# A change to a kernel

A Trainium2 kernel in raw Bass. Each change is traced through the code before it is run; then its result is given, and at the end why.

## The inputs

From the reference program:

~~~python
kernel_name = 'mk_gnn_ffn_d2_gnn_r16_4bb171'
~~~

The reference program's inputs, by name, type and shape:

~~~text
x: float32 [6250, 256]
src: int32 [100000]
dst: int32 [100000]
edge_attr_4: float32 [100000, 4]
edge_weight: float32 [100000]
L0_gnn_W1: float32 [256, 512]
L0_gnn_b1: float32 [512]
L0_gnn_W2: float32 [512, 256]
L0_gnn_b2: float32 [256]
L0_ffn_router_w: float32 [8, 256]
L0_ffn_w1: float32 [8, 256, 256]
L0_ffn_b1: float32 [8, 256]
L0_ffn_w2: float32 [8, 256, 256]
L0_ffn_b2: float32 [8, 256]
L1_gnn_mlp_w: float32 [5, 512, 256]
L1_gnn_mlp_b: float32 [5, 256]
L1_gnn_ew1: float32 [5, 1, 128]
L1_gnn_ew2: float32 [5, 3, 128]
L1_gnn_bn_g: float32 [5, 256]
L1_gnn_bn_b: float32 [5, 256]
L1_ffn_W_gat: float32 [256, 16]
L1_ffn_att_src: float32 [4, 4]
L1_ffn_att_dst: float32 [4, 4]
L1_ffn_b_gat: float32 [16]
L1_ffn_ln_gamma: float32 [16]
L1_ffn_ln_beta: float32 [16]
L1_ffn_W1: float32 [4, 256, 512]
L1_ffn_b1: float32 [4, 512]
L1_ffn_W2: float32 [4, 512, 256]
L1_ffn_b2: float32 [4, 256]
L1_ffn_edge_index: int32 [2, 65536]
~~~

## The kernel

This version passes the check below. Parts that the changes do not touch are left out, as marked.

~~~python
from contextlib import ExitStack
import concourse.bass as bass
# ... lines 3 to 8 stand in the diff
ds = bass.ds
P = 128
N, D = 6250, 256
NT = -(-N // P)
# ... lines 13 to 19 left out
NG = NT // GT
GW = GT * P
HW = GW // 2
U = 4
S = 4
SU = S * U
AHEAD = SU - U
V = 8
LAYERS = 5
HEADS, XD = 4, 4
HX = HEADS * XD
# ... lines 31 to 34 left out
START = 1
TW = D + 4
AW = HEADS + HX
# ... lines 38 to 40 left out
NC1 = chunks_of(E1)
# ... lines 42 to 44 left out
class Chain:
    def __init__(self, eng, sem, base=0):
        self.eng, self.sem, self.n = eng, sem, base
    def __call__(self, ins, wait=True):
        self.n = self.n + 1
        ins.then_inc(self.sem, 1)
        if wait:
            self.eng.wait_ge(self.sem, START + self.n)
def hold(eng):
    eng.nop(nofuse=True)
class Shared:
    pass
class Space:
    def __init__(self, nc, ctx, sems, name):
        self.nc, self.ctx, self.sems, self.name = nc, ctx, sems, name
    def sb(self, name, shape, dt=F32):
        return self.ctx.enter_context(self.nc.sbuf_tensor(f"{self.name}_{name}", shape, dt))[:]
    def ps(self, name, shape):
        return self.ctx.enter_context(self.nc.psum_tensor(f"{self.name}_{name}", shape, F32))[:]
    def sem(self, name, dma=False, pool_dma=False):
        handle = self.nc.alloc_semaphore(f"{self.name}_{name}")
        if not pool_dma:
            self.sems.append(handle)
        if not (dma or pool_dma):
            self.nc.sync.sem_inc(handle, START)
        return handle
class Sort:
# ... lines 72 to 92 stand in the diff
        link(nc.vector.tensor_scalar(self.tmp_i, self.key, 7, None, ALU.arith_shift_right))
        link(nc.vector.tensor_copy(self.win, self.tmp_i))
        link(nc.vector.tensor_scalar(self.tmp_j, self.key, P - 1, None, ALU.bitwise_and))
# ... lines 96 to 128 stand in the diff
        nc.vector.tensor_scalar(self.after, sh.chunkrow[0:NT, 0:self.nchunks], self.endcol[:, 0:1], None,
                                ALU.is_ge).then_inc(self.after_done, 1)
        for n, b in enumerate(range(0, self.nchunks, 512)):
            m = min(512, self.nchunks - b)
            dve.wait_ge(self.winsum, START + n + 1)
            nc.vector.tensor_scalar(self.cw[:, b:b + m], self.cwps[:, b:b + m], float(NT - 1), None,
# ... lines 135 to 146 stand in the diff
        for b in range(0, self.nchunks, 512):
            m = min(512, self.nchunks - b)
            nc.tensor.matmul(self.cwps[:, b:b + m], sh.ones[0:NT, 0:1], self.after[:, b:b + m], start=True,
                             stop=True).then_inc(self.winsum, 1)
class Scatter:
    def __init__(self, sp, parts, T, nchunks, row, rec, table, words):
        self.parts, self.T, self.row, self.rec, self.table, self.words = parts, T, row, rec, table, words
        self.sets = T // (2 * V)
        self.rest = T - self.sets * 2 * V
# ... lines 156 to 159 left out
    def pool(self, nc, pool, begin, count, first):
# ... lines 161 to 163 left out
        with pool.Fori(1 if first else 0, count) as i:
            for h in range(2):
                k = begin + i
                pool.wait_ge(self.written[h], k * (16 * V))
                self._send(nc, pool, h, (k * 2 + h) * V, V, k * 4 + (h * 2 + 2))
    def pool_rest(self, nc, pool):
        if self.rest:
            pool.wait_ge(self.written[0], self.sets * 16 * V)
            self._send(nc, pool, 0, self.sets * 2 * V, self.rest, self.sets * 4 + 2)
        pool.wait_ge(self.written[0], self.sets * 16 * V + 16 * self.rest)
        pool.wait_ge(self.written[1], self.sets * 16 * V)
    def _send(self, nc, pool, h, t, n, ready):
        p, w = self.parts, self.words
        flat = self.rec.rearrange("p t w -> p (t w)")
        nc.gpsimd.tensor_copy(self.at[h][0:p, 0:n], self.row[:, ds(t, n)]).then_inc(self.ready, 1)
# ... lines 179 to 191 left out
class Gather:
    def __init__(self, sp, nchunks, edges, words, table, width, tracked=True, place=True):
# ... lines 194 to 197 left out
        self.ready = [sp.sem(f"ready{s}") for s in range(S)]
        self.here = [sp.sem(f"here{s}", pool_dma=True) for s in range(S)]
        self.used = sp.sem("used") if tracked else None
    def act_set(self, nc, act, it, i, s):
        act.wait_ge(self.used, START + it * SU + s * U)
        nodes = self.edges[:, ds(i * SU + s * U, U), 0].bitcast(I32)
        nc.scalar.copy(self.idx[s], nodes).then_inc(self.ready[s], 1)
    def pool_set(self, nc, pool, it, s):
        pool.wait_ge(self.ready[s], START + it + 1)
# ... lines 207 to 211 left out
class Aggregate:
    def __init__(self, sp, sh, g, edges, cw, agg, weighted, agge=None, place=True):
        self.sh, self.g, self.edges, self.cw, self.agg, self.weighted, self.agge = sh, g, edges, cw, agg, weighted, agge
        self.hot = [sp.sb(f"hot{s}", [P, U, P]) for s in range(S)] if place else None
        self.hot_ready = sp.sem("hot_ready")
        self.bank = [sp.ps(f"bank{u}", [P, 512]) for u in range(U)]
# ... lines 218 to 223 stand in the diff
            for s in range(S):
                if s + 1 < S:
                    self._matrices(nc, dve, it0 + i, i, s + 1, edge_terms)
                elif not last:
                    self._matrices(nc, dve, it0 + i + 1, i + 1, 0, edge_terms)
# ... lines 229 to 233 left out
    def _matrices(self, nc, dve, it, i, s, edge_terms):
        dve.wait_ge(self.g.used, START + it * SU + s * U)
# ... lines 236 to 244 left out
        if edge_terms:
            dve.wait_ge(self.g.here[s], it * (16 * U) + 16 * U)
            ins = nc.vector.tensor_tensor(self.attr[s], self.edges[:, ds(i * SU + s * U, U), 2:6],
                                          self.g.rows[s][:, :, D:D + 1].to_broadcast([P, U, 4]), ALU.mult)
        ins.then_inc(self.hot_ready, 1)
    def _sums(self, nc, dve, it, i, s, edge_terms):
        for u, w in enumerate(windows_of(nc, mybir.EngineType.DVE, self.cw, i * SU + s * U, U)):
            dve.wait_ge(self.g.used, START + it * SU + (s * U + u + 1 + AHEAD))
# ... lines 253 to 267 stand in the diff
            if edge_terms:
                ins = nc.tensor.matmul(self.bank[u][0:4, D:D + P], self.attr[s][:, u, :], self.hot[s][:, u, :],
                                       start=True, stop=True)
            ins.then_inc(self.g.used, 1)
def group_rows(table, g):
    return table[ds(g * GW, GW), :].rearrange("(t p) d -> p t d", p=P)
class Ffn:
    def __init__(self, sp, sh, tok, E, HB, w1, b1, w2, b2, func, share, base, out):
        self.sh, self.tok, self.E, self.HB, self.func, self.share = sh, tok, E, HB, func, share
# ... lines 277 to 289 left out
        self.base_here, self.link, self.stored = sp.sem("base_here", dma=True), sp.sem("link"), sp.sem("stored")
# ... lines 291 to 300 left out
    def sp(self, nc, sp):
# ... lines 302 to 313 left out
        whole, rest = rows // P, rows % P
# ... lines 315 to 317 left out
        if rest:
            sp.dma_start(self.out[at + whole * P:at + rows, :], self.acc[0:rest, whole, :]).then_inc(self.stored, 16)
        sp.wait_ge(self.stored, START + NG * 16 + (16 if rest else 0))
# ... lines 321 to 382 left out
class Norm:
    def __init__(self, sp, sh, src, normed=None, both=None, tok=None, head=None, head_out=None, add=None,
                 summed=None):
        self.sh, self.src, self.normed, self.both, self.tok = sh, src, normed, both, tok
        self.head, self.head_out, self.add, self.summed = head, head_out, add, summed
# ... lines 388 to 392 left out
        self.here, self.link, self.stored = sp.sem("here", dma=True), sp.sem("link"), sp.sem("stored")
        self.var_done, self.root_done = sp.sem("var_done"), sp.sem("root_done")
        self.turned, self.xn_done, self.out_done = sp.sem("turned"), sp.sem("xn_done"), sp.sem("out_done")
# ... lines 396 to 402 left out
            self.prod = sp.ps("prod", [P, 512])
# ... lines 404 to 429 left out
    PER = 3
# ... lines 431 to 518 left out
class Degree:
    COLS = 16
    def __init__(self, sp, sh, win, place, out):
        self.sh, self.win, self.place, self.out = sh, win, place, out
        self.pairs = E1T // (2 * self.COLS)
        bf = mybir.dt.bfloat16
# ... lines 525 to 527 left out
        bank = sp.ps("bank", [P, 512])
        self.deg, self.col = bank[0:NT, 0:P], bank[:, P:P + NT]
        self.made, self.link = sp.sem("made"), sp.sem("link")
        self.counted = sp.sem("counted")
        self.some_done, self.root_done = sp.sem("some_done"), sp.sem("root_done")
        self.dinv_done, self.turned = sp.sem("dinv_done"), sp.sem("turned")
        self.stored = sp.sem("stored", dma=True)
    def dve(self, nc, dve):
        sh, n = self.sh, self.COLS
# ... lines 537 to 548 left out
        link = Chain(dve, self.link)
# ... lines 550 to 579 left out
class Layers:
    TILES = NP // HW
    LAST = N - (NP // HW - 1) * HW
    def __init__(self, sp, sh, scat, edges, cw, table, mlp_w, mlp_b, ew1, ew2, bn_g, bn_b):
        self.sh, self.scat, self.d, self.table = sh, scat, (mlp_w, mlp_b, ew1, ew2, bn_g, bn_b), table
# ... lines 585 to 587 left out
        both = FB * GW
# ... lines 589 to 594 left out
        self.a.hot = [hots[:, s * U * P:(s + 1) * U * P].rearrange("p (u n) -> p u n", u=U) for s in range(S)]
# ... lines 596 to 599 left out
        self.rstd, self.part = sp.sb("rstd", [P, FB]), sp.sb("part", [P, FB])
        self.turn = [sp.ps(f"turn{j}", [P, 512]) for j in range(2)]
        self.edge = sp.ps("edge", [P, 2, 512])
        self.link, self.var_done, self.root_done = sp.sem("link"), sp.sem("var_done"), sp.sem("root_done")
        self.loaded, self.w_here = sp.sem("loaded", dma=True), sp.sem("w_here", dma=True)
        self.normed, self.back = sp.sem("normed"), sp.sem("back")
        self.turned = sp.sem("turned")
# ... lines 607 to 620 left out
    def sp(self, nc, sp):
        mlp_w, mlp_b, ew1, ew2, bn_g, bn_b = self.d
        for to, src in ((self.b, mlp_b), (self.bn_g, bn_g), (self.bn_b, bn_b)):
            sp.dma_start(to, src.rearrange("l (f p) -> p (l f)", p=P),
                         allow_slow_non_contiguous=True).then_inc(self.loaded, 16)
        def layer(l, first):
# ... lines 627 to 631 left out
            with sp.Fori(0, NG) as g:
                it = l * NG + g
                for n, (t0, t1) in enumerate(self.PARTS):
                    for j in range(2):
                        sp.wait_ge(self.row_done[j], START + it * (4 - j) + (t1 + 1 - j) // 2)
# ... lines 637 to 641 left out
    def act(self, nc, act):
        sh = self.sh
        act.wait_ge(self.loaded, 48)
        nc.scalar.sem_inc(self.relu_done, 1)
        def layer(l, first):
            act.wait_ge(self.bn_ready, START + l + 1)
            hold(act)
            def group(g, j):
                it = l * NG + g
                func = ACT.Identity if first else ACT.Relu
                act.wait_ge(self.turned, START + it * GT)
# ... lines 653 to 678 left out
    def pool(self, nc, pool):
        def layer(l, first):
# ... lines 681 to 692 left out
            per = self.scat.sets // LAYERS
            self.scat.pool(nc, pool, l * per, per, first)
        self.each(pool, layer)
        self.scat.pool_rest(nc, pool)
# ... lines 697 to 702 stand in the diff
            def group(g, j):
                it = l * NG + g
                pe.wait_ge(self.normed, START + it + 1)
                for t in range(GT):
                    b = t % 2
                    pe.wait_ge(self.row_done[b], START + it * (4 - b) + t // 2)
# ... lines 709 to 711 left out
                    ins.then_inc(self.turned, 1)
            self.groups(pe, group)
            if not first:
                pe.wait_ge(self.relu_done, START + l * self.TILES + 1)
            hold(pe)
            with pe.Fori(0, self.g.turns) as i:
# ... lines 718 to 724 stand in the diff
            hold(pe)
            def edge(m):
                it = l * self.TILES + m
                pe.wait_ge(self.edge_used, START + it)
# ... lines 729 to 732 left out
            def mix(m, j):
                it = l * self.TILES + m
                pe.wait_ge(self.full_done, START + it + 1)
                pe.wait_ge(self.relu_done, START + it)
# ... lines 737 to 751 left out
    PER = 5
    def dve(self, nc, dve):
        sh = self.sh
# ... lines 755 to 758 left out
        nc.vector.sem_inc(self.bn_ready, 1)
        dve.wait_ge(self.loaded, 48)
        before = link0.n
        def layer(l, first):
            with dve.Fori(0, NG) as g:
                it = l * NG + g
                for n, (t0, t1) in enumerate(self.PARTS):
                    dve.wait_ge(self.stored[n], START + it * 16)
                    nc.vector.tensor_copy(self.rows[:, t0:t1, D:TW], sh.dinv_col[:, ds(g * GT + t0, t1 - t0)].rearrange(
                        "p (t o) -> p t o", o=1).to_broadcast([P, t1 - t0, TW - D]))
                    for t in range(t0, t1):
                        dve.wait_ge(self.turned, START + it * GT + (t + 1 + GT))
                        nc.vector.tensor_scalar(self.rows[:, t, 0:D], self.turn[t % 2][:, 0:D],
                                                sh.dinv_col[:, ds(g * GT + t, 1)], None,
                                                ALU.mult).then_inc(self.row_done[t % 2], 1)
# ... lines 774 to 778 left out
            for b in range(U):
                dve.wait_ge(self.a.added[b], START + (l + 1) * (NC1 // U))
            hold(dve)
            def full(m, j):
                it = l * self.TILES + m
                dve.wait_ge(self.edge_done, START + it + 1)
# ... lines 785 to 818 left out
            nc.vector.tensor_tensor(sh.shift, self.bn_b[:, ds(l * FB, FB)], self.part,
                                    ALU.subtract).then_inc(self.bn_ready, 1)
# ... lines 821 to 829 left out
class Shares:
    def __init__(self, sp, v, E, all_first, share):
        self.v, self.E, self.all_first, self.share = v, E, all_first, share
        self.rank, self.cmp, self.ex = (sp.sb(n, [P, NT, E]) for n in ("rank", "cmp", "ex"))
        self.most, self.total = sp.sb("most", [P, NT]), sp.sb("total", [P, NT])
        self.low_done, self.ex_done = sp.sem("gate_low"), sp.sem("gate_ex")
    def dve(self, nc, dve, link):
# ... lines 837 to 839 left out
        nc.vector.tensor_tensor(self.ex, self.v, wide(self.most), ALU.subtract).then_inc(self.low_done, 1)
        dve.wait_ge(self.ex_done, START + 1)
# ... lines 842 to 851 left out
    def act(self, nc, act):
        act.wait_ge(self.low_done, START + 1)
        nc.scalar.activation(self.ex, self.ex, ACT.Exp).then_inc(self.ex_done, 1)
class Attention:
    def __init__(self, sp, sh, h16, table, edges, cw, share, d):
        self.sh, self.h16, self.table, self.edges, self.cw, self.d = sh, h16, table, edges, cw, d
        self.share = share
        self.g = Gather(sp, NC2, edges, RD, table, AW, tracked=False)
        self.turns, self.pairs = NC2 // SU, NC2 // (2 * V)
        self.all = sh.agg.rearrange("p f n -> p (f n)")[:, 0:NC2 * AW].rearrange("p (c w) -> p c w", w=AW)
        self.att = sp.sb("att", [P, 5, HX])
        self.row = sp.sb("row", [P, NT, AW])
        self.prod = sp.sb("prod", [P, NT, HX])
# ... lines 865 to 887 stand in the diff
        self.var_done, self.root_done = sp.sem("var_done"), sp.sem("root_done")
        self.gate = Shares(sp, sp.sb("scores", [P, NT, XD]), XD, False, share)
    def sp(self, nc, sp):
        for n, src in enumerate(self.d):
# ... lines 892 to 894 left out
        sp.dma_start(self.table.rearrange("(t p) w -> p t w", p=P), self.row).then_inc(self.stored, 16)
# ... lines 896 to 901 left out
    def act(self, nc, act):
        sh = self.sh
        nodes = lambda c: self.edges[:, ds(c, U), 0].bitcast(I32)
        for s in range(S):
            nc.scalar.copy(self.g.idx[s], nodes(s * U)).then_inc(self.g.ready[s], 1)
        with act.Fori(0, self.turns) as i:
            for s in range(S):
# ... lines 909 to 911 left out
                nc.scalar.copy(self.all[:, ds(c, U), :], self.g.rows[s]).then_inc(self.kept, 1)
                act.wait_ge(self.spread, START + i * S + (s + 1))
                for u in range(U):
                    for a in range(HEADS):
                        ins = nc.scalar.activation(self.diag[s][:, u, a, :], sh.ident, ACT.Copy,
                                                   scale=self.g.rows[s][:, u, a:a + 1])
                ins.then_inc(self.diag_done, 1)
# ... lines 919 to 926 stand in the diff
            if not last:
                keep_turned(k + 1, 1 - h)
        keep_turned(0, 0)
        self.steps(act, step)
# ... lines 931 to 939 left out
    def pe(self, nc, pe):
        sh = self.sh
        nc.tensor.sem_inc(self.spread, S)
        with pe.Fori(0, self.turns) as i:
            for s in range(S):
                pe.wait_ge(self.diag_done, START + i * S + (s + 1))
                pe.wait_ge(self.cold_ready, START + i * S + (s + 1))
                pe.wait_ge(self.reduced, START + i * S + (s + 1))
                for u in range(U):
                    bank = self.banks[s % 2][:, u, :]
                    nc.tensor.matmul(bank, sh.ones, self.diag[s][:, u].rearrange("p a n -> p (a n)"), start=True,
                                     stop=False)
                    ins = nc.tensor.matmul(bank, self.cold[s][:, u, :], self.off.rearrange("p a n -> p (a n)"),
                                           start=False, stop=True)
                ins.then_inc(self.spread, 1)
        def look_up(k, h):
# ... lines 956 to 976 stand in the diff
                look_up(k + 1, 1 - h)
            pay(k, h)
        pe.wait_ge(self.reduced, START + self.turns * S + 2)
        look_up(0, 0)
        self.steps(pe, step)
    def dve(self, nc, dve):
        sh = self.sh
        link = Chain(dve, self.link)
# ... lines 985 to 987 left out
        for n, to in ((0, self.row[:, :, 0:HEADS]), (1, self.node[:, :, 0:HEADS])):
            link(nc.vector.tensor_tensor(self.prod, self.h16, across(n), ALU.mult))
            link(nc.vector.tensor_reduce(to, by_head(self.prod), AX.X, ALU.add))
        nc.vector.tensor_copy(self.row[:, :, HEADS:AW], self.h16).then_inc(self.rows_ready, 1)
# ... lines 992 to 995 left out
        nc.vector.sem_inc(self.reduced, 2)
# ... lines 997 to 1003 left out
        def largest(i, last):
            for s in range(S):
# ... lines 1006 to 1009 left out
                dve.wait_ge(self.spread, START + k + (1 + S))
# ... lines 1011 to 1014 left out
                for u, w in enumerate(windows):
                    dve.wait_ge(self.maxed, START + c + u)
                    to = self.top[:, ds(w, 1), :]
                    nc.vector.tensor_tensor(to, to, red[:, u:u + 1, :], ALU.max).then_inc(self.maxed, 1)
        matrices(0, 0, 0)
        with dve.Fori(0, self.turns - 1) as i:
            largest(i, False)
        largest(self.turns - 1, True)
        dve.wait_ge(self.maxed, START + NC2)
# ... lines 1024 to 1029 stand in the diff
            if not isinstance(k, int) or k:
                dve.wait_ge(self.paid, START + k - 1)
                hold(dve)
            for u in range(V):
# ... lines 1034 to 1046 stand in the diff
            dve.wait_ge(self.nodes_done, START + k + 1)
            dve.wait_ge(self.ex_done, START + k)
            hold(dve)
            nc.vector.tensor_tensor(self.z, rows[:, :, 0:HEADS], pn[:, :, 0:HEADS], ALU.add).then_inc(self.z_done, 1)
            dve.wait_ge(self.z_done, START + k * 3 + 1)
            nc.vector.scalar_tensor_tensor(self.z2, self.z, 0.2, self.z, ALU.mult, ALU.max).then_inc(self.z_done, 1)
            dve.wait_ge(self.z_done, START + k * 3 + 2)
# ... lines 1054 to 1066 stand in the diff
        with dve.Fori(1, self.pairs - 1) as i:
            for h in range(2):
# ... lines 1069 to 1075 stand in the diff
        link(nc.vector.reciprocal(self.low, den))
        wide = self.low.rearrange("p t (a o) -> p t a o", o=1).to_broadcast([P, NT, HEADS, XD])
        link(nc.vector.tensor_tensor(by_head(self.prod), by_head(out), wide, ALU.mult))
        link(nc.vector.tensor_tensor(self.prod, self.prod, across(2), ALU.add))
# ... lines 1080 to 1086 left out
        nc.vector.tensor_scalar(mean, mean, 1.0 / HX, LN_EPS, ALU.mult, ALU.add).then_inc(self.var_done, 1)
# ... lines 1088 to 1095 left out
class AddTurned:
    def __init__(self, sp, sh, table):
        self.sh, self.table = sh, table
# ... lines 1099 to 1101 left out
        self.turned = [sp.sem(f"turned{j}") for j in range(2)]
        self.added = [sp.sem(f"added{j}") for j in range(2)]
# ... lines 1104 to 1108 left out
    def sp(self, nc, sp):
        def load(t, j, n):
            sp.wait_ge(self.turned[j], START + n)
# ... lines 1112 to 1114 left out
    def pe(self, nc, pe):
        def turn(t, j, n):
            pe.wait_ge(self.here[j], n * 16 + 16)
            pe.wait_ge(self.added[j], START + n)
# ... lines 1119 to 1121 left out
            ins.then_inc(self.turned[j], 1)
        self.tiles(pe, turn)
    def dve(self, nc, dve):
        def add(t, j, n):
            dve.wait_ge(self.turned[j], START + n + 1)
            to = self.sh.agg[:, :, ds(t * P, P)]
            nc.vector.tensor_tensor(to, to, self.turn[j][:, 0:D].rearrange("p (f n) -> p f n", f=FB),
                                    ALU.add).then_inc(self.added[j], 1)
        self.tiles(dve, add)
def program(nc, x, src, dst, edge_attr_4, edge_weight, L0_gnn_W1, L0_gnn_b1, L0_gnn_W2, L0_gnn_b2, L0_ffn_router_w,
# ... lines 1132 to 1141 left out
    with ExitStack() as whole:
        sb = lambda name, shape, dt=F32: whole.enter_context(nc.sbuf_tensor(name, shape, dt))[:]
        sh = Shared()
        rows = sb("rows", [P, NP])
        cwC, cwD = rows[32:33, 0:NC1].bitcast(I32), rows[64:65, 0:NC2].bitcast(I32)
        sh.agge = rows[0:4, :]
        sh.h, sh.agg = sb("h", [P, FB, NP]), sb("agg", [P, FB, NP])
        sh.ident, sh.iota, sh.ones, sh.below = (sb(n, [P, P]) for n in ("ident", "iota", "ones", "below"))
        sh.wincol = sb("wincol", [P, NT])
        sh.scale, sh.shift, sh.dinv_col = sb("scale", [P, FB]), sb("shift", [P, FB]), sb("dinv_col", [P, NT])
        def cut(whole_tile):
            flat, at = whole_tile.rearrange("p f n -> p (f n)"), [0]
            def take(parts, *shape):
                n = 1
                for d in shape:
                    n *= d
                piece = flat[0:parts, at[0]:at[0] + n]
                at[0] += n
                return piece if len(shape) == 1 else piece.rearrange("p (t w) -> p t w", w=shape[1])
            return take
# ... lines 1162 to 1170 left out
        sh.chunkrow = take(P, NC1)
# ... lines 1172 to 1334 left out
        def dense(space, ffn, pool_part=None, ones=None):
            with nc.Block() as block:
# ... lines 1337 to 1347 left out
                def _(dve):
                    if ones is not None:
                        tile, done = ones
# ... lines 1351 to 1357 left out
        def first_ffn(space):
# ... lines 1359 to 1361 left out
            row = lambda a: a.rearrange("(o m) -> o m", o=1)
# ... lines 1363 to 1365 left out
                  (share, sp_.sem("done")))
        def first_mixture(space):
            sp_ = space("mix")
            share = sp_.sb("share", [P, NT, XB])
            with ExitStack() as part:
# ... lines 1371 to 1375 left out
                head_here, link, done = q.sem("head_here", dma=True), q.sem("link"), q.sem("done")
# ... lines 1377 to 1526 left out
~~~

## The check

Each version is built for the chip and then run in the instruction-level simulator with its race detector on. The run must end, and the outputs must be finite and agree with the reference within bounds. A version can fail by a data race, a semaphore race, a deadlock, NaN or inf, wrong values, a read of memory that it has not written, or a refusal by the build. The simulator fills memory that was never written with NaN and refuses most reads of bytes that still belong to an earlier tile. The race detector takes semaphore waits and drains, with what follows from them, as order. Queue order serves between TensorE's matmuls and transposes, except in the row-tile case below; on another engine it does not order a compute instruction's write after an earlier compute instruction's read, whatever the distance. It also counts as data races, when nothing orders them, two engines on one PSUM bank and 32-partition quadrant, reads included; two matmuls from different row tiles of one tiling mode into one bank and quadrant; and two Pool instructions in which different Q7 cores both read or both write the same 16 partitions, the cores being counted from each operand's start partition. A wait on an engine's compute instruction covers its earlier compute instructions. Most reads of SBUF or PSUM bytes last written under another tensor's name are refused, padding included.

## Change 1, to the kernel above

~~~diff
--- before.py
+++ after.py
@@ -3,6 +3,7 @@
 from concourse import mybir
 F32 = mybir.dt.float32
 I32 = mybir.dt.int32
+BF16 = mybir.dt.bfloat16
 ALU = mybir.AluOpType
 ACT = mybir.ActivationFunctionType
 AX = mybir.AxisListType
@@ -72,21 +73,22 @@
     def __init__(self, sp, sh, parts, T, nchunks, key, rec, row, cw):
         self.sh, self.parts, self.T, self.nchunks = sh, parts, T, nchunks
         self.key, self.rec, self.row, self.cw = key, rec, row, cw
-        self.tmp_i, self.tmp_j = sp.sb("tmp_i", [parts, T], I32), sp.sb("tmp_j", [parts, T], I32)
-        self.win, self.mask = sp.sb("win", [parts, T]), sp.sb("mask", [parts, T])
-        self.rank, self.pos = sp.sb("rank", [parts, T]), sp.sb("pos", [parts, T])
-        self.count = sp.sb("count", [parts, 1])
-        self.start, self.endcol = sp.sb("start", [P, 1]), sp.sb("endcol", [NT, 1])
-        self.ends = sp.sb("ends", [P, NT + 1])
-        self.len_i, self.len_j = sp.sb("len_i", [P, 1], I32), sp.sb("len_j", [P, 1], I32)
-        self.len_f = sp.sb("len_f", [P, 1])
+        self.win, self.pos = sp.sb("win", [parts, T]), sp.sb("pos", [parts, T])
+        self.mask = [sp.sb(f"mask{j}", [parts, T]) for j in range(2)]
+        self.rank = [sp.sb(f"rank{j}", [parts, T]) for j in range(2)]
+        self.tmp_i, self.tmp_j = self.mask[1].bitcast(I32), self.rank[1].bitcast(I32)
+        self.count, self.start = sp.sb("count", [parts, NT]), sp.sb("start", [P, NT])
+        self.endcol, self.ends = sp.sb("endcol", [NT, 1]), sp.sb("ends", [P, NT + 1])
+        self.len_i, self.len_j = sp.sb("len_i", [P, NT], I32), sp.sb("len_j", [P, NT], I32)
+        self.len_f = sp.sb("len_f", [P, NT])
         self.after = sp.sb("after", [NT, nchunks])
         self.sums = sp.ps("sums", [P, 512])
-        self.endps = self.sums[0:NT, 64:65]
+        self.earlier, self.all = self.sums[:, 0:NT], self.sums[:, 64:64 + NT]
+        self.endps = self.sums[0:NT, 128:129]
         self.cwps = sp.ps("cwps", [P, 1024])[0:1, :]
+        self.counted, self.ends_done = sp.sem("counted"), sp.sem("ends_done")
         self.link, self.summed, self.turned = sp.sem("link"), sp.sem("summed"), sp.sem("turned")
         self.after_done, self.winsum, self.rows_done = sp.sem("after_done"), sp.sem("winsum"), sp.sem("rows_done")
-    BEFORE, PER = 6, 8
     def dve(self, nc, dve):
         sh, parts = self.sh, self.parts
         link = Chain(dve, self.link)
@@ -96,33 +98,55 @@
         link(nc.vector.tensor_copy(self.rec[:, :, 1], self.tmp_j))
         link(nc.vector.memset(self.pos, 0.0))
         link(nc.vector.memset(self.ends[:, 0:1], 0.0))
-        before, per = self.BEFORE, self.PER
-        assert link.n == before
-        with dve.Fori(0, NT) as w:
-            link = Chain(dve, self.link, w * per + before)
-            link(nc.vector.tensor_scalar(self.mask, self.win, sh.wincol[0:parts, ds(w, 1)], 0.0, ALU.is_equal,
-                                         ALU.add, accum_out=self.count))
-            dve.wait_ge(self.summed, START + w + 1)
-            link(nc.vector.tensor_tensor(self.start[0:parts, :], self.sums[0:parts, 0:1],
-                                         self.ends[0:parts, ds(w, 1)], ALU.add))
-            link(nc.vector.tensor_tensor_scan(self.rank, sh.ones[0:parts, 0:1].to_broadcast([parts, self.T]),
-                                              self.mask, self.start[0:parts, 0:1], ALU.mult, ALU.add))
-            link(nc.vector.tensor_scalar(self.len_i, self.sums[:, 1:2], float(P - 1), None, ALU.add))
-            link(nc.vector.tensor_scalar(self.len_j, self.len_i, 7, 7, ALU.arith_shift_right,
-                                         ALU.arith_shift_left))
-            link(nc.vector.tensor_copy(self.len_f, self.len_j))
-            nc.vector.tensor_tensor(self.ends[:, ds(w + 1, 1)], self.ends[:, ds(w, 1)], self.len_f,
-                                    ALU.add).then_inc(self.link, 1)
-            link.n = link.n + 1
-            link(nc.vector.copy_predicated(self.pos, self.mask.bitcast(I32), self.rank))
-        link = Chain(dve, self.link, NT * per + before)
+        before = link.n
+        def counted(w, j):
+            dve.wait_ge(self.link, START + before + w - 1)
+            nc.vector.tensor_scalar(self.mask[j], self.win, sh.wincol[0:parts, ds(w, 1)], 0.0, ALU.is_equal, ALU.add,
+                                    accum_out=self.count[:, ds(w, 1)]).then_inc(self.link, 1)
+        with dve.Fori(0, NT // 2) as i:
+            for j in range(2):
+                counted(i * 2 + j, j)
+        counted(NT - 1, 0)
+        dve.wait_ge(self.link, START + before + NT)
+        nc.vector.sem_inc(self.counted, 1)
+        dve.wait_ge(self.summed, START + 1)
+        link = Chain(dve, self.link, before + NT)
+        link(nc.vector.tensor_scalar(self.len_i, self.all, float(P - 1), None, ALU.add))
+        link(nc.vector.tensor_scalar(self.len_j, self.len_i, 7, 7, ALU.arith_shift_right, ALU.arith_shift_left))
+        link(nc.vector.tensor_copy(self.len_f, self.len_j))
+        link(nc.vector.tensor_tensor_scan(self.ends[:, 1:NT + 1], sh.ones[:, 0:1].to_broadcast([P, NT]), self.len_f,
+                                          self.ends[:, 0:1], ALU.mult, ALU.add))
+        link(nc.vector.tensor_tensor(self.start, self.earlier, self.ends[:, 0:NT], ALU.add))
+        nc.vector.sem_inc(self.ends_done, 1)
+        before = link.n
+        def placed(w, n):
+            done = before + w * 3
+            for j in range(n):
+                dve.wait_ge(self.link, START + done - n + 1 + j)
+                nc.vector.tensor_scalar(self.mask[j], self.win, sh.wincol[0:parts, ds(w + j, 1)], None,
+                                        ALU.is_equal).then_inc(self.link, 1)
+            for j in range(n):
+                dve.wait_ge(self.link, START + done + 1 + j)
+                hold(dve)
+                nc.vector.tensor_tensor_scan(self.rank[j], sh.ones[0:parts, 0:1].to_broadcast([parts, self.T]),
+                                             self.mask[j], self.start[0:parts, ds(w + j, 1)], ALU.mult,
+                                             ALU.add).then_inc(self.link, 1)
+            for j in range(n):
+                dve.wait_ge(self.link, START + done + (2 * n + j if j else n + 1))
+                hold(dve)
+                nc.vector.copy_predicated(self.pos, self.mask[j].bitcast(I32), self.rank[j]).then_inc(self.link, 1)
+        with dve.Fori(0, NT // 2) as i:
+            placed(i * 2, 2)
+        placed(NT - 1, 1)
+        dve.wait_ge(self.link, START + before + NT * 3)
+        link = Chain(dve, self.link, before + NT * 3)
         link(nc.vector.tensor_scalar(self.pos, self.pos, -1.0, None, ALU.add))
         link(nc.vector.tensor_copy(self.tmp_i, self.pos))
         link(nc.vector.tensor_scalar(self.tmp_j, self.tmp_i, P - 1, None, ALU.bitwise_and))
-        link(nc.vector.tensor_copy(self.rank, self.tmp_j))
+        link(nc.vector.tensor_copy(self.rank[0], self.tmp_j))
         link(nc.vector.tensor_scalar(self.tmp_j, self.tmp_i, 7, None, ALU.arith_shift_right))
         link(nc.vector.tensor_copy(self.pos, self.tmp_j))
-        nc.vector.scalar_tensor_tensor(self.row, self.rank, float(self.nchunks), self.pos, ALU.mult,
+        nc.vector.scalar_tensor_tensor(self.row, self.rank[0], float(self.nchunks), self.pos, ALU.mult,
                                        ALU.add).then_inc(self.rows_done, 1)
         dve.wait_ge(self.turned, START + 1)
         link(nc.vector.tensor_copy(self.endcol, self.endps))
@@ -135,12 +159,10 @@
                                     ALU.min).then_inc(self.rows_done, 1)
     def pe(self, nc, pe):
         sh, parts = self.sh, self.parts
-        with pe.Fori(0, NT) as w:
-            pe.wait_ge(self.link, START + w * self.PER + (self.BEFORE + 1))
-            nc.tensor.matmul(self.sums[:, 0:1], sh.below[0:parts, :], self.count, start=True, stop=True)
-            nc.tensor.matmul(self.sums[:, 1:2], sh.ones[0:parts, :], self.count, start=True,
-                             stop=True).then_inc(self.summed, 1)
-        pe.wait_ge(self.link, START + NT * self.PER + self.BEFORE)
+        pe.wait_ge(self.counted, START + 1)
+        nc.tensor.matmul(self.earlier, sh.below[0:parts, :], self.count, start=True, stop=True)
+        nc.tensor.matmul(self.all, sh.ones[0:parts, :], self.count, start=True, stop=True).then_inc(self.summed, 1)
+        pe.wait_ge(self.ends_done, START + 1)
         nc.tensor.matmul(self.endps, self.ends[0:1, 1:NT + 1], sh.ones[0:1, 0:1], start=True,
                          stop=True).then_inc(self.turned, 1)
         pe.wait_ge(self.after_done, START + 1)
@@ -218,6 +240,7 @@
         self.added = [sp.sem(f"added{u}") for u in range(U)]
         if agge is not None:
             self.attr = [sp.sb(f"attr{s}", [P, U, 4]) for s in range(S)]
+            self.edge_added = sp.sem("edge_added")
     def dve(self, nc, dve, it0, edge_terms):
         turns = self.g.turns
         def turn(i, last):
@@ -253,15 +276,18 @@
             dve.wait_ge(self.added[(u - 1) % U], START + it * S + s + (u > 0))
             to = self.agg[:, :, ds(w * P, P)]
             prod = self.bank[u][:, 0:D].rearrange("p (f n) -> p f n", f=FB)
+            nc.vector.tensor_tensor(to, to, prod, ALU.add).then_inc(self.added[u], 1)
             if edge_terms:
+                dve.wait_ge(self.edge_added, START + it * SU + (s * U + u + U))
                 te = self.agge[:, ds(w * P, P)]
-                nc.vector.tensor_tensor(te, te, self.bank[u][0:4, D:D + P], ALU.add)
-            nc.vector.tensor_tensor(to, to, prod, ALU.add).then_inc(self.added[u], 1)
+                nc.vector.tensor_tensor(te, te, self.bank[u][0:4, D:D + P], ALU.add).then_inc(self.edge_added, 1)
     def pe_set(self, nc, pe, it, s, edge_terms):
         pe.wait_ge(self.hot_ready, START + it * S + (s + 1))
         pe.wait_ge(self.g.here[s], it * (16 * U) + 16 * U)
         for u in range(U):
             pe.wait_ge(self.added[u], START + it * S + s)
+            if edge_terms:
+                pe.wait_ge(self.edge_added, START + it * SU + (s * U + u + 1))
             for f in range(FB):
                 ins = nc.tensor.matmul(self.bank[u][:, f * P:(f + 1) * P], self.g.rows[s][:, u, f * P:(f + 1) * P],
                                        self.hot[s][:, u, :], start=True, stop=True)
@@ -697,6 +723,7 @@
     def pe(self, nc, pe):
         sh = self.sh
         nc.tensor.sem_inc(self.g.used, AHEAD)
+        nc.tensor.sem_inc(self.a.edge_added, U)
         nc.tensor.sem_inc(self.turned, GT)
         nc.tensor.sem_inc(self.mixed, 1)
         def layer(l, first):
@@ -718,7 +745,9 @@
                 for s in range(S):
                     self.a.pe_set(nc, pe, l * self.g.turns + i, s, first)
             pe.wait_ge(self.w_here, (l + 1) * 48)
-            if not first:
+            if first:
+                pe.wait_ge(self.a.edge_added, START + NC1 + U)
+            else:
                 pe.wait_ge(self.back, START + l * NG)
             for b in range(U):
                 pe.wait_ge(self.a.added[b], START + (l + 1) * (NC1 // U))
@@ -865,23 +894,25 @@
         self.node = sp.sb("node", [P, NT, 2 * HEADS])
         self.top, self.low = sp.sb("top", [P, NT, HEADS]), sp.sb("low", [P, NT, HEADS])
         self.sums = sp.sb("sums", [P, NT, AW])
-        bf = mybir.dt.bfloat16
-        self.cold = [sp.sb(f"cold{s}", [P, U, P], bf) for s in range(S)]
-        self.off = sp.sb("off", [P, HEADS, P], bf)
+        self.cold = [sp.sb(f"cold{s}", [P, U, P], BF16) for s in range(S)]
+        self.off = sp.sb("off", [P, HEADS, P], BF16)
         self.diag = [sp.sb(f"diag{s}", [P, U, HEADS, P]) for s in range(S)]
-        halves = [d.rearrange("p u a n -> p (u a) n") for d in self.diag]
-        self.hot, self.turned = ([halves[n][:, h * V:(h + 1) * V, :] for h in range(2)] for n in range(2))
+        self.hot, self.turned = ([d.rearrange("p u a n -> p (u a n)").bitcast(BF16)[:, h * V * P:(h + 1) * V * P].rearrange(
+            "p (u n) -> p u n", u=V) for h in range(2)] for d in self.diag[0:2])
+        self.ident = sp.sb("ident", [P, P], BF16)
         self.red = [sp.sb(f"red{h}", [P, U, HEADS]) for h in range(2)]
         self.z, self.z2 = sp.sb("z", [P, V, HEADS]), sp.sb("z2", [P, V, HEADS])
-        self.pay = [sp.sb(f"pay{h}", [P, V, AW]) for h in range(2)]
+        self.pay, self.pay_rest = [sp.sb(f"pay{h}", [P, V, AW]) for h in range(2)], sp.sb("pay_rest", [P, V, AW])
+        self.pay3 = [sp.sb(f"pay3_{h}", [P, 3, V, AW], BF16) for h in range(2)]
+        self.node3 = sp.sb("node3", [P, NT, 3, 2 * HEADS], BF16)
         self.banks = [sp.ps(f"banks{h}", [P, U, 512]) for h in range(2)]
-        self.pt, self.pn = self.banks[0][:, 0:2, :], [self.banks[0][:, 2 + h, :] for h in range(2)]
+        self.pt, self.pn = self.banks[0][:, 0, :].bitcast(BF16), [self.banks[0][:, 2 + h, :] for h in range(2)]
         self.pd = [self.banks[1][:, h, :] for h in range(2)]
         self.loaded, self.stored = sp.sem("loaded", dma=True), sp.sem("stored", dma=True)
         names = ("link", "rows_ready", "kept", "diag_done", "cold_ready", "maxed", "hot2", "turn_done", "turn_kept",
-                 "nodes_done", "z_done", "ex_done", "pay_done", "paid", "summed")
+                 "nodes_done", "z_done", "ex_done", "split", "pay_done", "paid", "summed")
         (self.link, self.rows_ready, self.kept, self.diag_done, self.cold_ready, self.maxed, self.hot2, self.turn_done,
-         self.turn_kept, self.nodes_done, self.z_done, self.ex_done, self.pay_done, self.paid,
+         self.turn_kept, self.nodes_done, self.z_done, self.ex_done, self.split, self.pay_done, self.paid,
          self.summed) = (sp.sem(n) for n in names)
         self.spread = sp.sem("spread")
         self.reduced = sp.sem("reduced")
@@ -919,8 +950,7 @@
                 nc.scalar.copy(self.g.idx[s], nodes(c + SU)).then_inc(self.g.ready[s], 1)
         def keep_turned(k, h):
             act.wait_ge(self.turn_done, START + k + 1)
-            nc.scalar.copy(self.turned[h].rearrange("p u n -> p (u n)").rearrange("p (b n) -> p b n", b=2),
-                           self.pt).then_inc(self.turn_kept, 1)
+            nc.scalar.copy(self.turned[h].rearrange("p u n -> p (u n)"), self.pt).then_inc(self.turn_kept, 1)
         def step(k, h, last):
             act.wait_ge(self.z_done, START + k * 3 + 3)
             nc.scalar.activation(self.pay[h][:, :, 0:HEADS], self.z, ACT.Exp).then_inc(self.ex_done, 1)
@@ -956,21 +986,23 @@
             pe.wait_ge(self.hot2, START + k + 1)
             pe.wait_ge(self.turn_kept, START + k)
             for u in range(V):
-                ins = nc.tensor.transpose(self.pt[:, u // 4, (u % 4) * P:(u % 4 + 1) * P], self.hot[h][:, u, :],
-                                          sh.ident)
+                ins = nc.tensor.transpose(self.pt[:, u * P:(u + 1) * P], self.hot[h][:, u, :], self.ident)
             ins.then_inc(self.turn_done, 1)
             windows = windows_of(nc, mybir.EngineType.PE, self.cw, k * V, V)
             pe.wait_ge(self.turn_kept, START + k + 1)
             hold(pe)
             for u, w in enumerate(windows):
-                ins = nc.tensor.matmul(self.pn[h][:, u * 2 * HEADS:(u + 1) * 2 * HEADS], self.turned[h][:, u, :],
-                                       self.node[:, ds(w, 1), :].rearrange("p o c -> p (o c)"), start=True, stop=True)
+                for q in range(3):
+                    ins = nc.tensor.matmul(self.pn[h][:, u * 2 * HEADS:(u + 1) * 2 * HEADS], self.turned[h][:, u, :],
+                                           self.node3[:, ds(w, 1), q, :].rearrange("p o c -> p (o c)"),
+                                           start=(q == 0), stop=(q == 2))
             ins.then_inc(self.nodes_done, 1)
         def pay(k, h):
             pe.wait_ge(self.pay_done, START + k + 1)
             for u in range(V):
-                ins = nc.tensor.matmul(self.pd[h][:, u * 32:u * 32 + AW], self.hot[h][:, u, :], self.pay[h][:, u, :],
-                                       start=True, stop=True)
+                for q in range(3):
+                    ins = nc.tensor.matmul(self.pd[h][:, u * 32:u * 32 + AW], self.hot[h][:, u, :],
+                                           self.pay3[h][:, q, u, :], start=(q == 0), stop=(q == 2))
             ins.then_inc(self.paid, 1)
         def step(k, h, last):
             if not last:
@@ -1024,6 +1056,12 @@
         link(nc.vector.tensor_tensor(self.top, self.top, self.node[:, :, 0:HEADS], ALU.add))
         link(nc.vector.tensor_scalar(self.low, self.top, 0.2, None, ALU.mult))
         link(nc.vector.tensor_tensor(self.node[:, :, HEADS:2 * HEADS], self.top, self.low, ALU.max))
+        node_rest = self.prod[:, :, 0:2 * HEADS]
+        link(nc.vector.tensor_copy(self.ident, sh.ident))
+        link(nc.vector.tensor_copy(self.node3[:, :, 0, :], self.node))
+        link(nc.vector.tensor_tensor(node_rest, self.node, self.node3[:, :, 0, :], ALU.subtract))
+        link(nc.vector.tensor_copy(self.node3[:, :, 1, :], node_rest))
+        link(nc.vector.tensor_tensor(self.node3[:, :, 2, :], node_rest, self.node3[:, :, 1, :], ALU.subtract))
         dve.wait_ge(self.kept, START + NC2 // U)
         hold(dve)
         def edge_matrices(k, h):
@@ -1034,13 +1072,27 @@
                 ins = nc.vector.tensor_scalar(self.hot[h][:, u, :], sh.iota, self.edges[:, ds(k * V + u, 1), 1], None,
                                               ALU.is_equal)
             ins.then_inc(self.hot2, 1)
-        def add(k, h):
+        def cut(k, h, part):
+            pay, rest, pay3 = self.pay[h], self.pay_rest, self.pay3[h]
+            dve.wait_ge(self.split, START + k * 4 + (part + 1))
+            if part == 0:
+                nc.vector.tensor_copy(pay3[:, 0], pay).then_inc(self.split, 1)
+            elif part == 1:
+                nc.vector.tensor_tensor(rest, pay, pay3[:, 0], ALU.subtract).then_inc(self.split, 1)
+            elif part == 2:
+                nc.vector.tensor_copy(pay3[:, 1], rest).then_inc(self.split, 1)
+            else:
+                nc.vector.tensor_tensor(pay3[:, 2], rest, pay3[:, 1], ALU.subtract).then_inc(self.pay_done, 1)
+        def add(k, h, last=False):
             windows = windows_of(nc, mybir.EngineType.DVE, self.cw, k * V, V)
             dve.wait_ge(self.paid, START + k + 1)
+            hold(dve)
             for u, w in enumerate(windows):
                 dve.wait_ge(self.summed, START + k * V + u)
                 to = self.sums[:, ds(w, 1), :].rearrange("p o c -> p (o c)")
                 nc.vector.tensor_tensor(to, to, self.pd[h][:, u * 32:u * 32 + AW], ALU.add).then_inc(self.summed, 1)
+                if u < 4 and not last:
+                    cut(k + 1, 1 - h, u)
         def step(k, h, last, first=False):
             rows = self.all[:, ds(k * V, V), :]
             pn = self.pn[h][:, 0:V * 2 * HEADS].rearrange("p (u c) -> p u c", u=V)
@@ -1054,13 +1106,16 @@
             nc.vector.tensor_tensor(self.z, self.z2, pn[:, :, HEADS:2 * HEADS], ALU.subtract).then_inc(self.z_done, 1)
             if not last:
                 edge_matrices(k + 1, 1 - h)
-            if not first:
-                add(k - 1, 1 - h)
             dve.wait_ge(self.ex_done, START + k + 1)
             pay = self.pay[h][:, :, HEADS:AW].rearrange("p u (a x) -> p u a x", a=HEADS)
             ex = self.pay[h][:, :, 0:HEADS].rearrange("p u (a o) -> p u a o", o=1).to_broadcast([P, V, HEADS, XD])
             nc.vector.tensor_tensor(pay, rows[:, :, HEADS:AW].rearrange("p u (a x) -> p u a x", a=HEADS), ex,
-                                    ALU.mult).then_inc(self.pay_done, 1)
+                                    ALU.mult).then_inc(self.split, 1)
+            if first:
+                for part in range(4):
+                    cut(k, h, part)
+            else:
+                add(k - 1, 1 - h)
         edge_matrices(0, 0)
         for h in range(2):
             step(h, h, False, h == 0)
@@ -1069,7 +1124,7 @@
                 step(i * 2 + h, h, False)
         for h in range(2):
             step(self.pairs * 2 - 2 + h, h, h == 1)
-        add(self.pairs * 2 - 1, 1)
+        add(self.pairs * 2 - 1, 1, True)
         dve.wait_ge(self.summed, START + NC2)
         den, out = self.sums[:, :, 0:HEADS], self.sums[:, :, HEADS:AW]
         link(nc.vector.tensor_scalar(den, den, 1e-16, None, ALU.add))
~~~

### Trace

1. The hunks, in order.
   - BF16 alias.
   - `Sort`: pairs `mask[0:2]`, `rank[0:2]`, with `tmp_i/tmp_j` aliased on index 1. `count`, `start`, `len_*` become NT=49 columns wide. There are new PSUM views `earlier`, `all`, a moved `endps`, and new semaphores `counted`, `ends_done`.
   - `Aggregate`: the edge add moves after the `added[u]` increment, with semaphore `edge_added`; PE waits follow it.
   - `Attention`: bf16 `hot`/`turned`/`ident`, one-bank `pt`, three-way splits `pay3`/`node3`, semaphore `split`, `add` moved behind the payload.

2. `Sort` counting. Does `mask[j]` get overwritten early? Trip w waits START+before+w-1, so count w-2, the last writer of that mask, is complete. w=0 passes at once; w=24 waits for the increment of w=22; w=48 runs as `counted(48, 0)` after 24 trips of two. `mask[1]` is also `tmp_i`, whose reader `tensor_copy(self.win, self.tmp_i)` is linked before. Each trip writes its own `count` column, so all 49 are written.

3. Sums. `dve.wait_ge(self.link, START + before + NT)` precedes the `counted` increment, so PE reads finished counts. Columns 0:49, 64:113 and 128 lie in one 2 KiB bank. All three matmuls use start=True and nothing accumulates, so cleared bits do no harm. Could the third matmul write the bank while DVE reads it? `ends_done` comes after the linked `start` op, which is DVE's last read of `earlier`. The K=1 matmul is likewise separated from the first two by that wait.

4. The scan computes state = 1*state + len, beginning from `ends[:, 0:1]`, memset to 0. Output columns 1..49 do not overlap the initial value. `start` = earlier + ends[0:49], the same sums as the old loop.

5. `placed`, n=2, order of increments: mask0, mask1, scan0, scan1, cp0, cp1 (6 = 2*3). For w=2, done=before+6: mask0 waits done-1, so the previous cp0 has finished reading mask0 and rank0. mask1 waits done, so cp1 has finished. scan0 waits done+1 and scan1 done+2, each its own mask. cp0 waits done+3 (scan0); cp1 waits done+5 (scan1 and cp0, the earlier writer of `pos`). The last call, w=48, n=1: waits done, done+1, done+2, total before+147 = NT*3. The closing wait is exactly reachable, and it frees `mask[1]`/`rank[1]` for the integer work.

6. `Aggregate`. `added[u]` now rises before the edge columns of bank u are read. May PE overwrite the bank? For matrix index k, PE waits START+k+1 with 4 already added by PE itself, hence k-3 edge adds, numbers 0..k-4; k-4 is the previous use of bank u. k=0..3 needs no DVE add. DVE's own wait START+k+4 means adds 0..k-1 are complete, so the read-modify-write of `agge` is serial. At k=0 this needs PE's `sem_inc`, issued at PE's start, so no cycle forms.

7. After the layer-0 loop PE waits START+NC1+U, the exact total, before it goes on towards reading `agge` and reusing PSUM. Later layers have edge_terms false and come after it. The agg add itself is still guarded by `added[(u-1)%U]`.

8. `Attention` layout. `diag[0]` is 2048 fp32, 4096 bf16; `hot[0]`, `hot[1]` take 0:1024 and 1024:2048, and `turned` the same in `diag[1]`. The old PE readers of `diag` are finished through `spread`, which DVE waits for in `largest`. `pt` has 1024 bf16 = 2048 bytes, one bank; eight transposes of 128 fill it at even, aligned offsets. The Trainium skill's PSUM page says 2-byte transposes write in pairs, right for aligned runs of even length, which these are. Output dtype equals input dtype, and ScalarE may read bf16 from PSUM.

9. New names. `ident` and `node3` are written by linked DVE instructions before `edge_matrices(0, 0)` raises `hot2`, and `look_up` waits on `hot2` before reading either. All three parts of `node3` are written. `node_rest` borrows `prod`, whose earlier uses are linked.

10. Accumulation. For each u, q=0 starts, q=1 and 2 add. The start of u+1 clears bits of the whole bank, but group u is already closed, and data stays. The `pn` and `pd` groups lie in separate banks (`banks[0][2+h]`, `banks[1][h]`), so two open groups never share one.

11. `split` counts per k: product, part 0, part 1, part 2 = 4. Waits k*4+1..+4 name exactly product, part 0, part 1, part 2. Part 3 raises `pay_done` instead, so is `pay_rest` safe when part 1 of k+1 rewrites it? `cut(k+1)` runs in `add(k)` after `paid` START+k+1; PE's `pay(k)` waited on `pay_done` START+k+1, which is part 3 of k. That chain closes it.

12. `pay3[h]` at k is rewritten after `paid` START+k, so PE's reading at k-2 is over. `pay[h]` is read by parts 0 and 1 of k-2; the product at k follows DVE's wait for part 1 there, and ACT's exp waits `z_done` of k, later on DVE. PE's `pay(k+2)` writes `pd[h]` after part 3 of k+2, inside `add(k+1)`, later than all of `add(k)`. When part 3 of k+1 releases `pay(k+1)` in the middle of `add(k)`, PE writes `pd[1-h]` while DVE reads `pd[h]`: different banks.

13. Deadlock? DVE step k raises `hot2` for k+1 before waiting on `paid` of k-1. PE needs for `pay(k-1)` only `pay_done` from DVE step k-1, and `look_up(k)` precedes it on PE. Step 0 cuts directly; step 1's `add(0, 0)` cuts (1, 1); the last `add` has last=True and cuts nothing. No cycle.

14. Values. One-hots are exact in bf16; three parts keep about 24 bits. Could a huge negative `top` overflow bf16 and turn the rest into NaN? The stored half is max(top, 0.2*top), a fifth of any negative extreme, within bf16's range.

15. Legality and space. `node3[:, ds(w, 1), q, :]` merges a size-1 dim of step 24; no element is skipped by it, though the builder's handling is not shown. Added bytes: 256 + 640 + 1920 + 2352, about 5 KiB per partition; the total cannot be formed from the printed lines. The set of [parts, T] buffers stays at six.

16. Weighing: no printed line leaves a fault. The riskiest new access is the shared `pay_rest`, closed by `dve.wait_ge(self.paid, START + k + 1)` with PE's `pay_done` wait; next is the edge read after `added[u]`, closed by PE's `edge_added` wait. The remaining risk is the unseen space total and builder checks. The forecast is that the version will pass.

Verdict before the run: it passes the check (chance of passing: 83 in 100).

### Result

The version passed the check.

## Why change 1 passed

A near version failed with a data race:

~~~text
PsumBankConflict: PSUM bank conflict (core 0): DVE READ(p1_sort_sums) and the earlier PE WRITE(p1_sort_sums) both use PSUM bank 0, partitions 0-31, and nothing orders them: the earlier instruction is PE instruction #3 and engine DVE is only synchronized with PE instructions through #2.
Prior Instruction I-271 :  PE Matmult wait:S[p1_sort_ends_done]>=2 out=[dt.float32@p1_sort_sums_set+128:[[512, 49], [1, 1]]] in=[dt.float32@ones_set:[[128, 1], [1, 1]], dt.float32@p1_sort_ends_set+1:[[50, 1], [1, 49]]] start_tensor_calc=True stop_tensor_calc=True tile_size=(32, 64) tile_position=(0, 0)  update:S[p1_sort_turned]++1
[cut]
~~~

From that version to this one (the hunks that bear on the fault; 15 others are left out):

~~~diff
--- before.py
+++ after.py
@@ -116,6 +117,6 @@
         link(nc.vector.tensor_tensor_scan(self.ends[:, 1:NT + 1], sh.ones[:, 0:1].to_broadcast([P, NT]), self.len_f,
                                           self.ends[:, 0:1], ALU.mult, ALU.add))
+        link(nc.vector.tensor_tensor(self.start, self.earlier, self.ends[:, 0:NT], ALU.add))
         nc.vector.sem_inc(self.ends_done, 1)
-        link(nc.vector.tensor_tensor(self.start, self.earlier, self.ends[:, 0:NT], ALU.add))
         before = link.n
         def placed(w, n):
~~~

The easiest place to break is the single PSUM bank of `self.sums`. It now holds `self.earlier`, `self.all` and `self.endps`, and PE must not write `self.endps` in its third matmul while DVE still has sums to read.

In this version the line `link(nc.vector.tensor_tensor(self.start, self.earlier, self.ends[:, 0:NT], ALU.add))` stands before `nc.vector.sem_inc(self.ends_done, 1)`. Its `link` makes DVE wait for that read to complete, so PE's `pe.wait_ge(self.ends_done, START + 1)` admits the `endps` matmul only after DVE's last read of `earlier`. DVE reads `endps` only after `turned`.

The near version raised `ends_done` first. The message fits those swapped lines: I-271 waits for `p1_sort_ends_done` at 2, writes `p1_sort_sums` at column 128, and is PE instruction #3, while DVE is synchronized with PE only through #2. The DVE read is likely the `start` addition, since the message names only its tensor.

The columns differ, 0:49 against 128, but the rule counts bank and 32-partition quadrant. The check states that rule, and the Trainium skill's PSUM page states that two engines on one bank and quadrant collide on the chip even at disjoint columns.

The trace in hindsight. The forecast was right. Step 3 decided it: it asks whether the third matmul can write the bank while DVE reads, and closes on `ends_done` after the linked `start` operation, the very order that the near version lacks.

Step 13 is false in "raises `hot2` for k+1 before waiting on `paid` of k-1": `edge_matrices(k + 1, 1 - h)` itself waits for `paid` at START + k, so pay(k-1) must finish first. No cycle follows, because `hot2` for k was raised in step k-1 and pay(k-1) needs nothing later.

Step 14 rests on left-out lines for the start value of `top`. Step 15 counts only the tiles added in `Attention`: the five `Sort` tiles widened from 1 to 49 columns add 5 * 48 * 4 = 960 bytes per partition. The pass settles the doubts of step 15 over space and the builder, for this build.

To carry over. When several results are packed into one PSUM bank, check that the semaphore releasing the next PE write is raised only after the other engine's last read of that bank has completed, even where the columns differ.
